# A change to a kernel

A Trainium2 kernel in Tile. Each change is traced through the code before it is run; then its result is given, and at the end why.

## The inputs

From the reference program:

~~~python
kernel_name = 'mk_gnn_preln_d2_gnn_r8_57db95'
~~~

The reference program's inputs, by name, type and shape:

~~~text
x: float32 [12500, 64]
src: int32 [200000]
dst: int32 [200000]
edge_attr_2: float32 [200000, 2]
edge_attr_64: float32 [200000, 64]
L0_gnn_u: float32 [1, 64]
L0_gnn_W1: float32 [128, 128]
L0_gnn_b1: float32 [128]
L0_gnn_W2: float32 [128, 64]
L0_gnn_b2: float32 [64]
L1_gnn_W_fc: float32 [64, 64]
L1_gnn_W_attn: float32 [1, 386]
L1_gnn_W_edge: float32 [2, 2]
L1_gnn_W_e2n: float32 [64, 2]
L1_gnn_W_m1: float32 [64, 64]
L1_gnn_W_m2: float32 [64, 64]
~~~

## The kernel

This version passes the check below. Parts that the changes do not touch are left out, as marked.

~~~python
from contextlib import ExitStack
import numpy as np
import concourse.bass as bass
import concourse.tile as tile
from concourse import mybir
from concourse._compat import with_exitstack
from concourse.masks import make_identity
F32 = mybir.dt.float32
F16 = mybir.dt.float16
BF16 = mybir.dt.bfloat16
I32 = mybir.dt.int32
AF = mybir.ActivationFunctionType
ALU = mybir.AluOpType
AX = mybir.AxisListType
PSUM = bass.MemoryType.PSUM
DRAM = bass.MemoryType.DRAM
P = 128
N = 12500
E = 200000
D = 64
H = 98
NP = P * H
T = 1563
EP = P * T
NTAB = NP + P
KT = 4
G4 = 4
C0 = 4
NEG = -1.0e38
MAGIC = 12582912.0
EPS = 1e-5
WN = 5
WG = 16
SG = WN * WG
R = 96
GB = R // WG
WB = 4
NBLK = 7
H1 = -(-(N - NBLK * R * WN) // P)
H2 = H - H1
N0 = P * H1
WC = WN * H
C1 = 32
ECAP = E * N0 // N + 1250
TA = -(-ECAP // P)
EPA = P * TA
GR = 8
ELOW = (E * N0 // N - 1250) // GR * GR
NR = (E - ELOW) // GR + 1
PADW = P + GR
W0 = 261
R1 = 68
WSC = 1024.0
def bc(ap, shape):
    return ap.to_broadcast(list(shape))
@with_exitstack
def gnn_kernel(ctx, tc, x, src, dstx, ea2, ea64, W1, b1, W2, b2, WfcT, wattn, Wedge, We2nT, Wm1, Wm2, pw, out,
               dbg=None):
    nc = tc.nc
    V, S, PE, PL, SY = nc.vector, nc.scalar, nc.tensor, nc.gpsimd, nc.sync
    cp = ctx.enter_context(tc.tile_pool(name="const", bufs=1))
    dr = ctx.enter_context(tc.tile_pool(name="dram", bufs=1, space=DRAM))
    def nodes(t):
        return (t[:N0, :].rearrange("(p h) f -> p h f", p=P), t[N0:NP, :].rearrange("(p h) f -> p h f", p=P))
    def part(views, c0, c1):
        return views[0][:, c0:c1, :] if c1 <= H1 else views[1][:, c0 - H1 : c1 - H1, :]
    tabs = [dr.tile([NTAB, 65], F32, name=f"tab{k}") for k in range(KT)]
    ztab = dr.tile([NTAB, 66], F32, name="ztab")
    etab = dr.tile([NTAB, 1], F32, name="etab")
    dE = dr.tile([EP + NP, 1], F32, name="dE")
    states = dr.tile([EPA + P, R1], F32, name="states")
    srcw = dr.tile([NR, P], I32, name="srcw")
    ea2w = dr.tile([NR, 2 * P], F32, name="ea2w")
    recd = dr.tile([NBLK * R, 4 * P], F32, name="recd")
    opd = dr.tile([NBLK * R // WB, P, WB * P], BF16, name="opd")
    ptd = dr.tile([NBLK * R // WB, P, WB * P], BF16, name="ptd")
    numt = dr.tile([NTAB, 65], F32, name="numt")
    attt = dr.tile([NTAB, 2], F32, name="attt")
    fst = dr.tile([NTAB, R1], F32, name="fst")
    tabv = [nodes(t) for t in tabs]
    zv, ev_ = nodes(ztab), nodes(etab)
    zs = cp.tile([P, H, 66], F32, name="zs")
    hT = cp.tile([P, NBLK, R], BF16, name="hT")
    cT = cp.tile([P, NBLK, R], F16, name="cT")
    cnt = cp.tile([P, H], F32, name="cnt")
    deg = cp.tile([P, H, 2], F32, name="deg")
    dsc = cp.tile([P, H1], I32, name="dsc")
    fin = cp.tile([P, H1], I32, name="fin")
    has = cp.tile([P, H1], F32, name="has")
    xn = cp.tile([P, H, D], F32, name="xn")
    NC0 = -(-T // W0)
    bad = cp.tile([P, NC0 + 1 + 2 * NBLK], F32, name="bad")
    badi = cp.tile([1, 1], I32, name="badi")
    V.memset(bad, 0.0)
    mid = ExitStack()
    mp = mid.enter_context(tc.tile_pool(name="mid", bufs=1))
    xbt = mp.tile([D, H, P], F32, name="xbt")
    l0 = ExitStack()
    l0.enter_context(tc.manual_schedule(engines={mybir.EngineType.SP}))
    lp = l0.enter_context(tc.tile_pool(name="l0", bufs=1))
    srci = lp.tile([P, T], I32, name="srci")
    sv0 = src[:EP].rearrange("(p t) -> p t", p=P)
    T0 = 64
    SY.dma_start(srci[:, :T0], sv0[:, :T0])
    pwt = cp.tile([P, 2], F32, name="pwt")
    SY.dma_start(pwt, pw)
    zero = zs.rearrange("p h f -> p (h f)")
    NZ = NTAB * 65 // P
    V.memset(zero, 0.0)
    def clear(k, pieces=4):
        tv = tabs[k].rearrange("(p h) f -> p (h f)", p=P)
        for c in range(pieces):
            a, b = NZ * c // pieces, NZ * (c + 1) // pieces
            SY.dma_start(tv[:, a:b], zero[:, a:b])
    NX = 12
    xbufs = [lp.tile([P, C0, 66], F32, name=f"xb{i}") for i in range(NX)]
    ea = ea64.rearrange("p (t f) -> p t f", f=D)
    def load(c):
        if c * C0 < T:
            w = min(C0, T - c * C0)
            SY.dma_start(xbufs[c % NX][:, :w, :D], ea[:, c * C0 : c * C0 + w, :])
    load(0)
    clear(0)
    load(1)
    load(2)
    clear(1)
    SY.dma_start(srci[:, T0:], sv0[:, T0:])
    for c in range(3, 6):
        load(c)
    clear(2)
    for c in range(6, 9):
        load(c)
    clear(3)
    for c in range(9, NX - 1):
        load(c)
    tab_of = [0] * 6 + [0, 1] * 6 + [0, 1, 2] * 6
    tab_of += [t % KT for t in range(T - len(tab_of))]
    ident = cp.tile([P, P], F32, name="ident")
    make_identity(nc, ident)
    tp = cp.tile([P, 1], F32, name="tp")
    PL.iota(tp, pattern=[[0, 1]], base=0, channel_multiplier=1, allow_small_or_imprecise_dtypes=True)
    io = cp.tile([P, P], F32, name="io")
    PL.iota(io, pattern=[[1, P]], base=0, channel_multiplier=0, allow_small_or_imprecise_dtypes=True)
    io490 = cp.tile([P, WC], F16, name="io490")
    PL.iota(io490, pattern=[[1, WC]], base=0, channel_multiplier=0, allow_small_or_imprecise_dtypes=True)
    for t in xbufs:
        V.memset(t[:, :, 64:65], 1.0)
        V.tensor_copy(t[:, :, 65:66], bc(pwt[:, None, 0:1], [P, C0, 1]))
    srcf = lp.tile([P, T], F32, name="srcf")
    V.tensor_copy(srcf[:, :T0], srci[:, :T0])
    trash = cp.tile([P, 1], F32, name="trash")
    V.tensor_scalar(trash, tp, float(NP), None, op0=ALU.add)
    iob = cp.tile([P, P], BF16, name="iob")
    V.tensor_copy(iob, io)
    idb = cp.tile([P, P], BF16, name="idb")
    V.tensor_copy(idb, ident)
    eps = cp.tile([P, 1], F32, name="eps")
    V.memset(eps, EPS)
    b2b = cp.tile([P, D], F32, name="b2b")
    w1s = cp.tile([P, P], F32, name="w1s")
    b1s = cp.tile([P, 1], F32, name="b1s")
    w2s = cp.tile([P, D], F32, name="w2s")
    wz = cp.tile([P, 67], F32, name="wz")
    vb = cp.tile([P, 2], F32, name="vb")
    mb = cp.tile([P, 2, D], F32, name="mb")
    mv = cp.tile([2, 2, D], F32, name="mv")
    w2c = cp.tile([P, D], F32, name="w2c")
    b2c = cp.tile([P, D], F32, name="b2c")
    def weights(wp_, ps0):
        SY.dma_start(b2b, bc(b2[None, :], [P, D]))
        SY.dma_start(w1s, W1)
        SY.dma_start(b1s, b1[:, None])
        SY.dma_start(w2s, W2)
        V.memset(wz, 0.0)
        V.memset(wz[D:, 66:67], 1.0 / D)
        SY.dma_start(wz[:D, :D], WfcT)
        blks = wp_.tile([D, 6], F32, name="blks")
        SY.dma_start(blks, wattn[0, : 6 * D].rearrange("(k f) -> f k", f=D))
        we = wp_.tile([2, 1], F32, name="we")
        SY.dma_start(we, wattn[0, 6 * D :][:, None])
        wed = wp_.tile([2, 2], F32, name="wed")
        SY.dma_start(wed, Wedge)
        we2 = wp_.tile([2, D], F32, name="we2")
        SY.dma_start(we2, We2nT)
        wm = wp_.tile([D, 2, D], F32, name="wm")
        SY.dma_start(wm[:, 0, :], Wm1)
        SY.dma_start(wm[:, 1, :], Wm2)
        yield 0.0
        yield 3.0
        red = wp_.tile([P, 2], F32, name="red")
        V.tensor_reduce(red[:, 0:1], w2s, axis=AX.X, op=ALU.add)
        V.tensor_scalar(red[:, 0:1], red[:, 0:1], 1.0 / D, None, op0=ALU.mult)
        V.tensor_scalar(w2c, w2s, red[:, 0:1], None, op0=ALU.subtract)
        V.tensor_reduce(red[:, 1:2], b2b, axis=AX.X, op=ALU.add)
        V.tensor_scalar(red[:, 1:2], red[:, 1:2], 1.0 / D, None, op0=ALU.mult)
        V.tensor_scalar(b2c, b2b, red[:, 1:2], None, op0=ALU.subtract)
        yield 1.0
        pt = ps0.tile([P, 512], F32, name="ptx")
        PE.transpose(pt[:D, :D], wz[:D, :D], ident[:D, :D])
        wfn = wp_.tile([D, D], F32, name="wfn")
        V.tensor_copy(wfn, pt[:D, :D])
        yield 3.0
        pq = ps0.tile([P, 512], F32, name="ptx")
        PE.matmul(pq[:D, 0:1], wfn, blks[:, 0:1], start=True, stop=True)
        PE.matmul(pq[:D, 1:2], wfn, blks[:, 3:4], start=True, stop=True)
        V.tensor_copy(wz[:D, D : D + 2], pq[:D, 0:2])
        yield 3.0
        pr = ps0.tile([P, 512], F32, name="ptx")
        PE.matmul(pr[:, 0:2], bc(we, [2, P]), wed, start=True, stop=True)
        PE.matmul(pr[:, 64:128], bc(wed[:, 0:1], [2, P]), we2, start=True, stop=True)
        PE.matmul(pr[:, 128:192], bc(wed[:, 1:2], [2, P]), we2, start=True, stop=True)
        V.tensor_copy(vb, pr[:, 0:2])
        V.tensor_copy(mb.rearrange("p a b -> p (a b)"), pr[:, 64:192])
        yield 3.0
        pw_ = ps0.tile([P, 512], F32, name="ptx")
        for k in range(2):
            PE.matmul(pw_[:2, k * D : (k + 1) * D], blks[:, k + 1 :: 3], wm[:, k, :], start=True, stop=True)
        V.tensor_copy(mv.rearrange("p a b -> p (a b)"), pw_[:2, : 2 * D])
        yield 3.0
    dpf = lp.tile([P, T], BF16, name="dpf")
    dhf = lp.tile([P, T], BF16, name="dhf")
    wp = l0.enter_context(tc.tile_pool(name="l0w", bufs=3))
    wq = l0.enter_context(tc.tile_pool(name="win", bufs=1))
    psr = l0.enter_context(tc.tile_pool(name="psr", bufs=2, space=PSUM))
    psy = l0.enter_context(tc.tile_pool(name="psy", bufs=2, space=PSUM))
    psh = l0.enter_context(tc.tile_pool(name="psh", bufs=1, space=PSUM))
    psx = l0.enter_context(tc.tile_pool(name="psx", bufs=3, space=PSUM))
    def place(pp, hh, v, tmp):
        m, b = tmp
        V.tensor_scalar(m, v, float(N0), None, op0=ALU.is_ge)
        V.tensor_scalar(b, v, 1.0 / H2, (0.5 - N0) / H2 - 0.5, op0=ALU.mult, op1=ALU.add)
        V.tensor_scalar(b, b, MAGIC, MAGIC, op0=ALU.add, op1=ALU.subtract)
        V.tensor_scalar(hh, v, 1.0 / H1, 0.5 / H1 - 0.5, op0=ALU.mult, op1=ALU.add)
        V.tensor_scalar(hh, hh, MAGIC, MAGIC, op0=ALU.add, op1=ALU.subtract)
        V.tensor_tensor(b, b, hh, op=ALU.subtract)
        V.tensor_tensor(b, b, m, op=ALU.mult)
        V.tensor_tensor(pp, b, hh, op=ALU.add)
        V.scalar_tensor_tensor(v, hh, -float(H1), v, op0=ALU.mult, op1=ALU.add)
        V.tensor_scalar(hh, hh, float(H1 - H2), float(H1 - N0), op0=ALU.mult, op1=ALU.add)
        V.tensor_tensor(hh, hh, m, op=ALU.mult)
        V.tensor_tensor(v, v, hh, op=ALU.add)
        V.scalar_tensor_tensor(v, b, -float(H2), v, op0=ALU.mult, op1=ALU.add)
    hist = psh.tile([P, 512], F32, name="hist")
    def side():
        yield from weights(wq, psx)
        SY.dma_start(xn[:, :H1, :], x[:N0, :].rearrange("(p h) f -> p h f", p=P))
        SY.dma_start(xn[:, H1:, :], x[N0:, :].rearrange("(p h) f -> p h f", p=P))
        for c in range(0, T, W0):
            w = min(W0, T - c)
            di = wq.tile([P, W0 + 1], I32, name="di0")
            a = dstx[c : c + 1]
            SY.dma_start(di[:, : w + 1], bass.AP(tensor=a.tensor, offset=a.offset, ap=[[T, P], [1, w + 1]]))
            vx = wq.tile([P, W0 + 1], F32, name="plx")
            v = vx[:, 1:]
            m, b, hh, pp = (wq.tile([P, W0], F32, name=f"pl{i}") for i in range(4))
            if c == 0:
                V.tensor_copy(srcf[:, T0:], srci[:, T0:])
# ... lines 258 to 261 left out
            V.tensor_copy(dpf[:, c : c + w], pp[:, :w])
            V.tensor_copy(dhf[:, c : c + w], v[:, :w])
            yield 5.0
        for t in range(T):
            op = wp.tile([P, P], BF16, name="op")
            V.tensor_scalar(op, iob, dpf[:, t : t + 1], None, op0=ALU.is_equal)
            oh = wp.tile([P, H], BF16, name="oh")
            V.tensor_scalar(oh, iob[:, :H], dhf[:, t : t + 1], None, op0=ALU.is_equal)
            PE.matmul(hist[:, :H], op, oh, start=(t == 0), stop=(t == T - 1))
            yield 0.32
        V.tensor_copy(cnt, hist[:, :H])
        tot = wq.tile([P, 4], F32, name="tot")
        V.tensor_reduce(tot[:, 0:1], cnt[:, :H1], axis=AX.X, op=ALU.add)
        V.tensor_reduce(tot[:, 1:2], cnt[:, H1:], axis=AX.X, op=ALU.add)
        tri = wq.tile([P, 2, P], F32, name="tri")
# ... lines 277 to 279 left out
        pb = psx.tile([P, 512], F32, name="ptx")
# ... lines 281 to 284 left out
        ends = wq.tile([P, H], F32, name="ends")
        ones = wq.tile([P, H], F32, name="ones")
# ... lines 287 to 291 left out
        el = wq.tile([P, 1], F32, name="el")
        V.memset(el, float(E))
        S.dma_start(etab[NP:, :], el)
        f = wq.tile([P, H1], F32, name="f")
        V.tensor_scalar(f, ends[:, :H1], -1.0, 0.0, op0=ALU.add, op1=ALU.max)
        V.tensor_scalar(fin, f, float(EPA - 1), None, op0=ALU.min)
        none = wq.tile([P, H1], F32, name="none")
        PL.iota(none, pattern=[[1, H1]], base=EP, channel_multiplier=H1, allow_small_or_imprecise_dtypes=True)
        V.tensor_tensor(f, ends[:, :H1], cnt[:, :H1], op=ALU.subtract)
        V.tensor_tensor(f, f, none, op=ALU.subtract)
        V.tensor_scalar(has, cnt[:, :H1], 0.0, None, op0=ALU.is_gt)
        V.tensor_tensor(f, f, has, op=ALU.mult)
        V.tensor_tensor(dsc, f, none, op=ALU.add)
        V.tensor_copy(deg[:, :, 1], cnt)
        V.tensor_scalar(bad[:, NC0 : NC0 + 1], ends[:, H1 - 1 : H1], float(EPA), None, op0=ALU.is_gt)
        yield 4.0
        for b in range(NBLK):
            n0 = N0 + b * R * WN
            en = wq.tile([R, 6], F32, name="en", bufs=2)
            S.dma_start(en[:, 0:1], etab[n0 - 1 : n0 - 1 + R * WN, :].rearrange("(r w) o -> r (w o)", w=WN)[:, 0:1])
            S.dma_start(en[:, 1:], etab[n0 : n0 + R * WN, :].rearrange("(r w) o -> r (w o)", w=WN))
            wr = wq.tile([R, 2], F32, name="wr", bufs=2)
# ... lines 314 to 320 left out
            ri = wq.tile([R, 1], I32, name="ri", bufs=2)
            V.tensor_scalar(ri, wr[:, 0:1], float(NR - 1), None, op0=ALU.min)
            sw = wq.tile([R, P], I32, name="sw")
            PL.indirect_dma_start(out=sw, out_offset=None, in_=srcw, in_offset=bass.IndirectOffsetOnAxis(ap=ri, axis=0))
            ew = wq.tile([R, 2 * P], F32, name="ew")
            PL.indirect_dma_start(out=ew, out_offset=None, in_=ea2w, in_offset=bass.IndirectOffsetOnAxis(ap=ri, axis=0))
            yield 1.0
            rec = wq.tile([R, 4, P], F32, name="rec")
            dl = rec[:, 0, :]
# ... lines 330 to 336 left out
            S.dma_start(recd[b * R : (b + 1) * R, :], rec.rearrange("r a e -> r (a e)"))
            yield 2.0
            pl = [wq.tile([R, P], F32, name=f"w{i}") for i in range(5)]
            V.tensor_copy(pl[0], sw)
# ... lines 341 to 346 left out
            px = psx.tile([P, 512], F32, name="ptx")
            for i, a in enumerate((2, 0, 3)):
                PE.transpose(px[:, i * R : (i + 1) * R], pl[a], ident[:R, :R])
            pT = wq.tile([P, R], F32, name="pT", bufs=2)
            S.copy(pT, px[:, :R])
            S.copy(hT[:, b, :], px[:, R : 2 * R])
            S.copy(cT[:, b, :], px[:, 2 * R : 3 * R])
            yield 4.0
            for i0 in range(0, R, WB):
                os = wq.tile([P, WB, P], BF16, name="os", bufs=3)
                ps = wq.tile([P, WB, P], BF16, name="ps", bufs=3)
                for i in range(WB):
                    V.tensor_scalar(os[:, i, :], iob, pT[:, i0 + i : i0 + i + 1], None, op0=ALU.is_equal)
                px = psx.tile([P, 512], F32, name="ptx")
                for i in range(WB):
                    PE.matmul(px[:, i * P : (i + 1) * P], os[:, i, :], idb, start=True, stop=True)
                S.copy(ps.rearrange("p a b -> p (a b)"), px[:, : WB * P])
                k = (b * R + i0) // WB
                S.dma_start(opd[k], os.rearrange("p a b -> p (a b)"))
                S.dma_start(ptd[k], ps.rearrange("p a b -> p (a b)"))
                yield 0.65
        bm = wq.tile([P, 2], F32, name="bm")
        V.tensor_reduce(bm[:, 0:1], bad, axis=AX.X, op=ALU.max)
        px = psx.tile([P, 512], F32, name="ptx")
        PE.transpose(px[:1, :P], bm[:, 0:1], ident)
        V.tensor_reduce(bm[:1, 1:2], px[:1, :P], axis=AX.X, op=ALU.max)
        V.tensor_scalar(badi, bm[:1, 1:2], 0.0, None, op0=ALU.is_gt)
    LNW = 7
    def norm():
        for c0 in range(0, H, LNW):
            w = LNW
            xs = xn[:, c0 : c0 + w, :]
            mn = wp.tile([P, w], F32, name="ln_m", bufs=2)
            V.tensor_reduce(mn, xs, axis=AX.X, op=ALU.add)
            V.tensor_scalar(mn, mn, 1.0 / D, None, op0=ALU.mult)
            xc = wp.tile([P, w, D], F32, name="ln_c", bufs=2)
            V.tensor_tensor(xc, xs, bc(mn[:, :, None], [P, w, D]), op=ALU.subtract)
            sq = wp.tile([P, w, D], F32, name="ln_s", bufs=2)
            S.activation(sq, xc, AF.Square)
            yield 1.5
            vr = wp.tile([P, w], F32, name="ln_v", bufs=2)
            V.tensor_reduce(vr, sq, axis=AX.X, op=ALU.add)
            S.activation(vr, vr, AF.Sqrt, bias=eps, scale=1.0 / D)
            V.reciprocal(vr, vr)
            S.activation(sq, xc, AF.Relu)
            V.tensor_tensor(zs[:, c0 : c0 + w, :D], sq, bc(vr[:, :, None], [P, w, D]), op=ALU.mult)
            V.tensor_tensor(xc, xc, bc(b2c[:, None, :], [P, w, D]), op=ALU.add)
            yield 2.0
            for j in range(0, w, 4):
                k = min(4, w - j)
                pt = psx.tile([P, 512], F32, name="ptx")
                for i in range(k):
                    PE.transpose(pt[:D, i * P : (i + 1) * P], xc[:, j + i, :], ident)
                S.copy(xbt[:, c0 + j : c0 + j + k, :].rearrange("p h n -> p (h n)"), pt[:D, : k * P])
    def spread():
        z1 = wq.tile([P, 256], F32, name="z1")
        V.memset(z1, 0.0)
        SY.dma_start(ztab[NP:, :], z1[:, :66])
        SY.dma_start(states[EPA:, :], z1[:, :R1])
        left = NP - N0 - NBLK * R * WN
        if left > 0:
            SY.dma_start(numt[NP - left : NP, :], z1[:left, :65])
            SY.dma_start(attt[NP - left : NP, :], z1[:left, :2])
        dv = dE[:EPA, :].rearrange("(p t) o -> p (t o)", p=P)
        for c in range(0, TA, 256):
            w = min(256, TA - c)
            SY.dma_start(dv[:, c : c + w], z1[:, :w])
        yield
        step = 512
        for r in range(0, NR, step):
            n = min(step, NR - r)
            a = src[ELOW + GR * r : ELOW + GR * r + 1]
            SY.dma_start(srcw[r : r + n, :], bass.AP(tensor=a.tensor, offset=a.offset, ap=[[GR, n], [1, P]]))
            a = ea2[2 * (ELOW + GR * r) : 2 * (ELOW + GR * r) + 1]
            yield
            SY.dma_start(ea2w[r : r + n, :], bass.AP(tensor=a.tensor, offset=a.offset, ap=[[2 * GR, n], [1, 2 * P]]))
            yield
    groups = [(t, min(G4, T - t)) for t in range(0, T, G4)]
    NGR = len(groups)
    sides = side()
    norms = norm()
    spr = spread()
    kept = {}
    def g_rows(g):
        t0, w = groups[g]
        pr = psr.tile([P, G4, P], F32, name="pr")
        for i in range(w):
            PE.transpose(pr[:, i, :], bc(srcf[:, t0 + i : t0 + i + 1], [P, P]), ident)
        kept[g, "r"] = pr
    def g_same(g):
        t0, w = groups[g]
        pr = kept.pop((g, "r"))
        same = wp.tile([P, G4, P], F32, name="same")
        V.tensor_tensor(same[:, :w], pr[:, :w], bc(srcf[:, t0 : t0 + w, None], [P, w, P]), op=ALU.is_equal)
        kept[g, "s"] = same
    def g_sum(g):
        t0, w = groups[g]
        same = kept.pop((g, "s"))
        xb = xbufs[(t0 // C0) % NX]
        py = psy.tile([P, G4, 66], F32, name="py")
        for i in range(w):
            PE.matmul(py[:, i, :], same[:, i, :], xb[:, (t0 + i) % C0, :], start=True, stop=True)
        y = wp.tile([P, G4, 66], F32, name="y", bufs=5)
        S.copy(y[:, :w].rearrange("p a b -> p (a b)"), py[:, :w].rearrange("p a b -> p (a b)"))
        kept[g, "y"] = y
    def g_add(g):
        t0, w = groups[g]
        y = kept.pop((g, "y"))
        ix = wp.tile([P, G4], F32, name="ix", bufs=4)
        V.tensor_scalar(ix[:, :w], y[:, :w, 65], pwt[:, 1:2], None, op0=ALU.is_lt)
        V.scalar_tensor_tensor(ix[:, :w], srcf[:, t0 : t0 + w], trash, ix[:, :w], op0=ALU.subtract, op1=ALU.mult)
        ixi = wp.tile([P, G4], I32, name="ixi", bufs=5)
        V.tensor_scalar(ixi[:, :w], ix[:, :w], trash, None, op0=ALU.add)
        for i in range(w):
            PL.indirect_dma_start(
                out=tabs[tab_of[t0 + i]], out_offset=bass.IndirectOffsetOnAxis(ap=ixi[:, i : i + 1], axis=0),
                in_=y[:, i, :65], in_offset=None, compute_op=ALU.add)
    owed = 0.0
    done_side = done_norm = False
    for gi in range(NGR + 3):
        for lag, f in ((0, g_rows), (1, g_same), (2, g_sum), (3, g_add)):
            if 0 <= gi - lag < NGR:
                f(gi - lag)
        if gi + NX - 1 - 2 < NGR and gi >= 2:
            load(gi - 2 + NX - 1)
        if gi >= 10:
            next(spr, None)
        if gi < 3:
            continue
        owed += 2.9
        while owed > 0 and not (done_side and done_norm):
            if not done_norm and (gi % 12 == 11 or done_side) and gi > 24:
                for _ in range(2):
                    c = next(norms, None)
                    done_norm = c is None
                    owed -= c or 0.0
                if not done_side:
                    break
            elif not done_side:
                c = next(sides, None)
                done_side = c is None
                owed -= c or 0.0
            else:
                break
        if done_side:
            owed = 0.0
    for g in (sides, norms, spr):
        for _ in g:
# ... lines 495 to 497 left out
    tpool = m2.enter_context(tc.tile_pool(name="tabin", bufs=3))
    gp = m2.enter_context(tc.tile_pool(name="grp", bufs=3))
    psA = m2.enter_context(tc.tile_pool(name="psA", bufs=2, space=PSUM))
    psB = m2.enter_context(tc.tile_pool(name="psB", bufs=1, space=PSUM))
    psC = m2.enter_context(tc.tile_pool(name="psC", bufs=2, space=PSUM))
    psD = m2.enter_context(tc.tile_pool(name="psD", bufs=2, space=PSUM))
    psE = m2.enter_context(tc.tile_pool(name="psE", bufs=1, space=PSUM))
    scat = []
    ca = [(c, min(4, H1 - c)) for c in range(0, H1, 4)]
    cb = [(c, min(4, H - c)) for c in range(H1, H, 4)]
    cols = []
    while ca or cb:
        cols += ca[:2] + cb[:1]
        ca, cb = ca[2:], cb[1:]
    def st_load(g):
        c0, w = cols[g]
        parts = []
        for k in range(KT):
            tk = tpool.tile([P, 4, 65], F32, name=f"tk{k}")
            (SY if k % 2 == 0 else S).dma_start(tk[:, :w], part(tabv[k], c0, c0 + w))
            parts.append(tk)
        kept[g, "parts"] = parts
    def st_cat(g):
        c0, w = cols[g]
# ... lines 522 to 524 left out
        cat = gp.tile([P, 4, P], F32, name="cat")
        S.copy(cat[:, :w, :D], zs[:, c0 : c0 + w, :D])
        V.tensor_tensor(cat[:, :w, D:], q[0][:, :w, :D], q[2][:, :w, :D], op=ALU.add)
        V.tensor_tensor(deg[:, c0 : c0 + w, 0:1], q[0][:, :w, D:], q[2][:, :w, D:], op=ALU.add)
        pa = psA.tile([P, 512], F32, name="pa")
        for i in range(w):
            PE.transpose(pa[:, i * P : (i + 1) * P], cat[:, i, :], ident)
        h_ = gp.tile([P, 512], F32, name="h_")
        S.copy(h_[:, : w * P], pa[:, : w * P])
        kept[g, "h"] = h_
    def st_w1(g):
        c0, w = cols[g]
        n = w * P
        pb = psB.tile([P, 512], F32, name="pb")
        PE.matmul(pb[:, :n], w1s, kept.pop((g, "h"))[:, :n], start=True, stop=True)
        h1 = gp.tile([P, 512], F32, name="h1")
        S.activation(h1[:, :n], pb[:, :n], AF.Relu, bias=b1s)
        kept[g, "h1"] = h1
    def st_w2(g):
        c0, w = cols[g]
        n = w * P
        h1 = kept.pop((g, "h1"))
        pc = psC.tile([P, 512], F32, name="pc")
        PE.matmul(pc[:D, :n], w2c, h1[:, :n], start=True, stop=True)
        px = psE.tile([P, 4, D], F32, name="px")
        for i in range(w):
            PE.matmul(px[:, i, :], h1[:, i * P : (i + 1) * P], w2s, start=True, stop=True)
        xc = gp.tile([D, 512], F32, name="xc")
        V.tensor_tensor(xc[:, :n], pc[:D, :n], xbt[:, c0 : c0 + w, :].rearrange("p h n -> p (h n)"), op=ALU.add)
        q = gp.tile([P, 512], F32, name="q")
# ... lines 555 to 559 left out
    def st_z(g):
        c0, w = cols[g]
        q = kept.pop((g, "q"))
        pz = psD.tile([P, 4, P], F32, name="pz")
# ... lines 564 to 566 left out
        rs = gp.tile([P, 4], F32, name="rs")
# ... lines 568 to 578 left out
    NG = len(cols)
# ... lines 580 to 589 left out
    ep = ctx.enter_context(tc.tile_pool(name="edge", bufs=1))
    gt = ctx.enter_context(tc.tile_pool(name="gath", bufs=4))
    st = ctx.enter_context(tc.tile_pool(name="small", bufs=3))
    psf = ctx.enter_context(tc.tile_pool(name="psF", bufs=1, space=PSUM))
    src1 = src[:EPA].rearrange("(p t) -> p t", p=P)
    ea21 = ea2[: 2 * EPA].rearrange("(p t c) -> p t c", p=P, c=2)
    base = ep.tile([P, TA], F32, name="base")
    flag = ep.tile([P, TA], BF16, name="flag")
    sing = ep.tile([P, 4], F32, name="sing")
    fixi = ep.tile([P, 1], I32, name="fixi")
    kcol = ep.tile([P, 1], F32, name="kcol")
    carry = [ep.tile([P, R1], F32, name=f"carry{i}") for i in range(2)]
# ... lines 602 to 608 left out
    def fetch1(ci):
        if ci < len(chunks):
            t0, w = chunks[ci]
            si = gt.tile([P, C1], I32, name="si")
            SY.dma_start(si[:, :w], src1[:, t0 : t0 + w])
            e2 = gt.tile([P, C1, 2], F32, name="e2")
            SY.dma_start(e2[:, :w, :], ea21[:, t0 : t0 + w, :])
            ids[ci] = si, e2
    def gather(ci):
        if ci >= len(chunks):
            return
        t0, w = chunks[ci]
        g = gt.tile([P, C1 + 1, R1], F32, name="g")
        for i in range(w):
            PL.indirect_dma_start(
                out=g[:, i + 1, :66], out_offset=None, in_=ztab,
                in_offset=bass.IndirectOffsetOnAxis(ap=ids[ci][0][:, i : i + 1], axis=0))
        gs[ci] = g
# ... lines 627 to 629 left out
    ini = st.tile([P, 66], F32, name="ini", bufs=1)
    ine = st.tile([P, 1], F32, name="ine", bufs=1)
    d0 = st.tile([P, 1], I32, name="d0", bufs=1)
# ... lines 633 to 638 left out
    mq = mo.enter_context(tc.tile_pool(name="mom", bufs=1))
    mw = mo.enter_context(tc.tile_pool(name="momw", bufs=2))
    pm = mo.enter_context(tc.tile_pool(name="psM", bufs=1, space=PSUM))
    pmu = pm.tile([P, 512], F32, name="pmu")
    for h in range(H):
        PE.matmul(pmu[:2, :D], deg[:, h, :], zs[:, h, :D], start=(h == 0), stop=(h == H - 1))
    mu = mq.tile([2, D], F32, name="mu")
    S.activation(mu, pmu[:2, :D], AF.Copy, scale=1.0 / E)
    mub = mq.tile([P, D], F32, name="mub")
    pmb = pm.tile([P, 512], F32, name="pmb")
    PE.matmul(pmb[:, :D], bc(ident[:2, 1:2], [2, P]), mu, start=True, stop=True)
    V.tensor_copy(mub, pmb[:, :D])
    pk = pm.tile([P, 512], F32, name="pk")
    MB = 7
    for c0 in range(0, H, MB):
        sc = mw.tile([P, MB, 3, D], F32, name="sc")
# ... lines 655 to 661 left out
    ms = mq.tile([2, 3, D], F32, name="ms")
    S.activation(ms.rearrange("p a b -> p (a b)"), pk[:2, : 3 * D], AF.Copy, scale=1.0 / E)
    df_, mk = ms[:, 0, :], ms[:, 1:, :]
    dt = mq.tile([2, 2, D], F32, name="dt")
# ... lines 666 to 671 left out
    sg = mq.tile([2, 2, D], F32, name="sg")
    S.activation(sg, mk, AF.Sign)
    V.tensor_tensor(mk, mk, sg, op=ALU.mult)
# ... lines 675 to 678 left out
    V.tensor_tensor(mk, mk, sg, op=ALU.mult)
    V.tensor_tensor(mk, mk, mv, op=ALU.mult)
    ks = mq.tile([2, 1], F32, name="ks")
    V.tensor_reduce(ks, mk.rearrange("p a b -> p (a b)"), axis=AX.X, op=ALU.add)
    on1 = mq.tile([2, P], F32, name="on1")
# ... lines 684 to 686 left out
    s3 = ep.tile([P, 3, H], BF16, name="s3")
    sr = mq.tile([P, 2, H], F32, name="sr")
# ... lines 689 to 695 left out
    eq = mq.tile([P, TA], F32, name="eq")
    df = mq.tile([P, TA], F32, name="df")
    di = mq.tile([P, TA], I32, name="di")
    dpi = mq.tile([P, TA], I32, name="dpi")
    SY.dma_start(di, dstx[1 : EPA + 1].rearrange("(p t) -> p t", p=P))
    S.dma_start(dpi, dstx[:EPA].rearrange("(p t) -> p t", p=P))
    V.tensor_copy(df, di)
    V.tensor_tensor(eq, df, dpi, op=ALU.is_equal)
    V.tensor_scalar(flag, eq, 1.0, -NEG, op0=ALU.subtract, op1=ALU.mult)
    V.tensor_tensor_scan(base, eq, base, ini[:, 65:66], op0=ALU.mult, op1=ALU.add)
    V.tensor_scalar(base, base, kcol, None, op0=ALU.add)
    V.tensor_copy(sing[:, 0:1], eq[:, 0:1])
    V.tensor_tensor(sing[:, 1:2], df[:, 0:1], df[:, TA - 1 : TA], op=ALU.is_equal)
    V.tensor_tensor(sing[:, 1:2], sing[:, 1:2], sing[:, 0:1], op=ALU.mult)
    lim = mq.tile([P, 4], F32, name="lim")
# ... lines 711 to 720 left out
    ap_ = win.enter_context(tc.tile_pool(name="amat", bufs=2))
    aw = win.enter_context(tc.tile_pool(name="aw", bufs=3))
    ar_ = win.enter_context(tc.tile_pool(name="arow", bufs=1))
    psg = win.enter_context(tc.tile_pool(name="psg", bufs=2, space=PSUM))
    psw = win.enter_context(tc.tile_pool(name="psw", bufs=3, space=PSUM))
    pso = win.enter_context(tc.tile_pool(name="pso", bufs=1, space=PSUM))
    pst = win.enter_context(tc.tile_pool(name="pst", bufs=1, space=PSUM))
    wts = {}
    def logits(b):
        sT = ar_.tile([P, R], F32, name="sT", bufs=2)
        junk = ar_.tile([P, H], BF16, name="junk")
        pend = []
        def select():
            i, g, j = pend.pop(0)
            V.scalar_tensor_tensor(junk, iob[:, :H], hT[:, b, i : i + 1], g[:, j * H : (j + 1) * H],
                                   op0=ALU.is_equal, op1=ALU.mult, accum_out=sT[:, i : i + 1])
        pts = {}
        def fetch(k):
            if k < R // WB:
                pts[k] = aw.tile([P, WB, P], BF16, name="pts", bufs=4)
                SY.dma_start(pts[k].rearrange("p a b -> p (a b)"), ptd[b * R // WB + k])
# ... lines 742 to 744 left out
        for i in range(R):
            j = i % WB
            if j == 0:
                fetch(i // WB + 2)
                g = psg.tile([P, 512], F32, name="pg")
            for k in range(3):
                PE.matmul(g[:, j * H : (j + 1) * H], pts[i // WB][:, j, :], s3[:, k, :], start=(k == 0), stop=(k == 2))
            pend.append((i, g, j))
            if len(pend) > 3:
                select()
            yield
        while pend:
            select()
        wts[b, "s"] = sT
    def softmax(b):
        n0 = N0 + b * R * WN
        sT = wts.pop((b, "s"))
        rec = ar_.tile([R, 4, P], F32, name="rec1")
        SY.dma_start(rec.rearrange("r a e -> r (a e)"), recd[b * R : (b + 1) * R, :])
        d5 = ar_.tile([R, 2, WN], F32, name="d5", bufs=2)
        SY.dma_start(d5[:, 0, :], ztab[n0 : n0 + R * WN, 65:66].rearrange("(r w) o -> r (w o)", w=WN))
        V.tensor_scalar(d5[:, 0, :], d5[:, 0, :], kcol[:R], None, op0=ALU.add)
        ps = pst.tile([P, 512], F32, name="pst_")
        PE.transpose(ps[:R, :P], sT, ident)
        a = ar_.tile([R, P], F32, name="arow_a")
        V.tensor_tensor(a, ps[:R, :P], rec[:, 1, :], op=ALU.add)
        mk = ar_.tile([R, WN, P], F32, name="mk5")
        for w in range(WN):
            V.tensor_scalar(mk[:, w, :], rec[:, 0, :], float(w), None, op0=ALU.is_equal)
        tm = ar_.tile([R, WN, P], F32, name="tm5")
        t1 = ar_.tile([R, P], F32, name="arow_t")
        V.tensor_tensor(tm, mk, bc(d5[:, 0, :, None], [R, WN, P]), op=ALU.mult)
        V.tensor_reduce(t1, tm.rearrange("r w e -> r e w"), axis=AX.X, op=ALU.add)
        V.tensor_tensor(a, a, t1, op=ALU.add)
        V.scalar_tensor_tensor(a, a, 0.01, a, op0=ALU.mult, op1=ALU.max)
# ... lines 780 to 784 left out
        V.tensor_tensor(a, a, t1, op=ALU.subtract)
        V.tensor_scalar(a, a, 0.0, None, op0=ALU.min)
        S.activation(a, a, AF.Exp)
        PE.transpose(ps[:, P : P + R], a, ident[:R, :R])
        w16 = ar_.tile([P, 2, R], F16, name="w16")
        wf = ar_.tile([P, 2, R], F32, name="wf", bufs=2)
        V.tensor_scalar(wf[:, 1, :], ps[:, P : P + R], WSC, None, op0=ALU.mult)
        V.tensor_copy(w16[:, 0, :], wf[:, 1, :])
        V.tensor_copy(wf[:, 0, :], w16[:, 0, :])
# ... lines 794 to 796 left out
        at = ar_.tile([R, WN, 2], F32, name="at", bufs=2)
# ... lines 798 to 802 left out
    def sums(b):
        wf = wts[b, "w"]
        ops = {}
        def fetch(k):
            if k < R // WB:
                ops[k] = aw.tile([P, WB, P], BF16, name="ops", bufs=4)
                SY.dma_start(ops[k].rearrange("p a b -> p (a b)"), opd[b * R // WB + k])
        fetch(0)
        fetch(1)
        prep, pend = {}, []
        def product(i):
            W, hd = prep.pop(i)
            pw3 = psw.tile([P, 512], F32, name="pw3")
            for k in range(2):
                PE.matmul(pw3[:, :WC], W[:, k, :], hd, start=(k == 0), stop=(k == 1))
            pend.append((i, pw3))
        def evac():
            i, pw3 = pend.pop(0)
            q = i % WG
            if q == 0:
                wts["A"] = ap_.tile([P, H, SG], F32, name="A")
            A = wts["A"]
            S.copy(A[:, :, q * WN : (q + 1) * WN], pw3[:, :WC].rearrange("p (h w) -> p h w", w=WN))
            if q < WG - 1:
                return
            gg = (b * R + i) // WG
            po = pso.tile([P, 512], F32, name="po")
            def prod(h):
                PE.matmul(po[:SG, :65], A[:, h, :], zs[:, h, :65], start=(h == 0), stop=(h == H - 1))
            def outp():
                o = aw.tile([SG, 65], F32, name="onum")
                S.activation(o, po[:SG, :65], AF.Copy, scale=1.0 / WSC)
                SY.dma_start(numt[N0 + gg * SG : N0 + (gg + 1) * SG, :], o)
            for h in range(H):
                late.append(lambda h=h: prod(h))
            late.append(outp)
        for i in range(R + 4):
            if i < R:
                if i % WB == 0:
                    fetch(i // WB + 2)
                W = aw.tile([P, 2, P], F16, name="W", bufs=4)
                for k in range(2):
                    S.activation(W[:, k, :], ops[i // WB][:, i % WB, :], AF.Copy, scale=wf[:, k, i : i + 1])
                hd = aw.tile([P, WC], F16, name="hd", bufs=4)
                V.tensor_scalar(hd, io490, cT[:, b, i : i + 1], None, op0=ALU.is_equal)
                prep[i] = W, hd
# ... lines 849 to 855 left out
            if i < R:
                yield
    def windows():
        for _ in logits(0):
            yield
        softmax(0)
        yield
        for b in range(NBLK):
            a = sums(b)
            c = logits(b + 1) if b + 1 < NBLK else iter(())
            for _ in a:
                next(c, None)
                yield
            for _ in c:
                pass
            if b + 1 < NBLK:
                softmax(b + 1)
                yield
        while late:
            late.pop(0)()
    NU = R + 1 + NBLK * R + NBLK - 1
# ... lines 877 to 883 left out
    def advance(frac):
        nonlocal made
        while made < NU * frac:
            if next(units, 0) == 0:
                break
            made += 1
    for ci, (t0, w) in enumerate(chunks):
# ... lines 891 to 896 left out
        u = st.tile([P, C1], F32, name="u")
# ... lines 898 to 900 left out
        att = st.tile([P, C1], F32, name="att")
        V.scalar_tensor_tensor(att[:, :w], u[:, :w], 0.01, u[:, :w], op0=ALU.mult, op1=ALU.max)
        M = st.tile([P, C1 + 1], F32, name="M")
# ... lines 904 to 909 left out
        ar = st.tile([P, 2, C1 + 1], F32, name="ar")
# ... lines 911 to 914 left out
        ex = st.tile([P, 2, C1 + 1], F32, name="ex")
# ... lines 916 to 934 left out
    fp = ctx.enter_context(tc.tile_pool(name="fix", bufs=1))
    K = 67
    pf = psf.tile([P, 512], F32, name="pf")
    pt = pf[:, : 3 * P].rearrange("p (a b) -> p a b", a=3)
    fl = fp.tile([P, 1], F32, name="fl")
# ... lines 940 to 943 left out
    tr = fp.tile([K, 3, P], F32, name="tr")
    V.tensor_copy(tr.rearrange("p a b -> p (a b)"), pt[:K, :3, :].rearrange("p a b -> p (a b)"))
    mu_ = fp.tile([K, P + 1], F32, name="mu_")
    V.memset(mu_[:, 0:1], NEG)
    V.tensor_tensor_scan(mu_[:, 1:], tr[:, 2, :], tr[:, 1, :], NEG, op0=ALU.add, op1=ALU.max)
    fx = fp.tile([K, 2, P], F32, name="fx")
# ... lines 950 to 954 left out
    up = fp.tile([K, P + 1], F32, name="up")
# ... lines 956 to 960 left out
    rowf = fp.tile([P, R1], F32, name="rowf")
    PL.indirect_dma_start(out=rowf, out_offset=None, in_=states,
                          in_offset=bass.IndirectOffsetOnAxis(ap=fixi, axis=0))
    cf = fp.tile([P, 8], F32, name="cf")
# ... lines 965 to 974 left out
    op_ = ctx.enter_context(tc.tile_pool(name="outp", bufs=2))
    ov = (out[:N0, :].rearrange("(p h) f -> p h f", p=P), out[N0:NP, :].rearrange("(p h) f -> p h f", p=P))
    nv, av = nodes(numt), nodes(attt)
    def finish(c0, w, num, at, den):
        o = op_.tile([P, 7, D], F32, name="o")
        o2 = op_.tile([P, 7, D], F32, name="o2")
        V.tensor_tensor(o[:, :w], bc(at[:, :, 0:1], [P, w, D]), bc(mb[:, 0:1, :], [P, w, D]), op=ALU.mult)
        V.tensor_tensor(o2[:, :w], bc(at[:, :, 1:2], [P, w, D]), bc(mb[:, 1:2, :], [P, w, D]), op=ALU.mult)
        V.tensor_tensor(o[:, :w], o[:, :w], num, op=ALU.add)
        V.tensor_tensor(o[:, :w], o[:, :w], o2[:, :w], op=ALU.add)
        V.tensor_tensor(o[:, :w], o[:, :w], bc(den[:, :, None], [P, w, D]), op=ALU.mult)
        V.tensor_tensor(o[:, :w], o[:, :w], xn[:, c0 : c0 + w, :], op=ALU.add)
        SY.dma_start(part(ov, c0, c0 + w), o[:, :w])
    for c0 in range(H1, H, 7):
        w = min(7, H - c0)
        r = op_.tile([P, 7, 65], F32, name="rw")
        SY.dma_start(r[:, :w], part(nv, c0, c0 + w))
        a = op_.tile([P, 7, 2], F32, name="ra")
        SY.dma_start(a[:, :w], part(av, c0, c0 + w))
        rc = op_.tile([P, 7], F32, name="rcw")
# ... lines 995 to 997 left out
    for c0 in range(0, H1, 7):
        w = min(7, H1 - c0)
        r = op_.tile([P, 7, R1], F32, name="r")
# ... lines 1001 to 1003 left out
        rc = op_.tile([P, 7], F32, name="rc")
# ... lines 1005 to 1007 left out
    with tc.If(nc.values_load(badi[0:1, 0:1], min_val=0, max_val=1)):
        with tc.tile_pool(name="any", bufs=2) as qp, tc.tile_pool(name="psAny", bufs=1, space=PSUM) as qs:
            z0 = qp.tile([P, 11, R1], F32, name="z0", bufs=1)
# ... lines 1011 to 1014 left out
            with tc.For_i(0, T, 1) as t:
                si = qp.tile([P, 2], I32, name="qsi")
                SY.dma_start(si[:, 0:1], sv0[:, bass.ds(t, 1)])
                SY.dma_start(si[:, 1:2], dstx[1:].rearrange("(p t) -> p t", p=P)[:, bass.ds(t, 1)])
                e2 = qp.tile([P, 1, 2], F32, name="qe2")
                SY.dma_start(e2, ea2[: 2 * EP].rearrange("(p t c) -> p t c", p=P, c=2)[:, bass.ds(t, 1), :])
                zr = qp.tile([P, 66], F32, name="qzr")
                PL.indirect_dma_start(out=zr, out_offset=None, in_=ztab,
                                      in_offset=bass.IndirectOffsetOnAxis(ap=si[:, 0:1], axis=0))
                zd = qp.tile([P, 66], F32, name="qzd")
                PL.indirect_dma_start(out=zd, out_offset=None, in_=ztab,
                                      in_offset=bass.IndirectOffsetOnAxis(ap=si[:, 1:2], axis=0))
                old = qp.tile([P, R1], F32, name="qold")
                PL.indirect_dma_start(out=old, out_offset=None, in_=fst,
                                      in_offset=bass.IndirectOffsetOnAxis(ap=si[:, 1:2], axis=0))
                a = qp.tile([P, 6], F32, name="qa")
# ... lines 1031 to 1036 left out
                pq = qs.tile([P, 512], F32, name="pq")
                PE.transpose(pq[:, :P], bc(a[:, 5:6], [P, P]), ident)
                PE.transpose(pq[:, P : 2 * P], bc(a[:, 0:1], [P, P]), ident)
                same = qp.tile([P, 2, P], F32, name="qsame")
# ... lines 1041 to 1044 left out
                new = qp.tile([P, R1], F32, name="qnew")
# ... lines 1046 to 1049 left out
                y = qp.tile([P, R1], F32, name="qy")
# ... lines 1051 to 1053 left out
                ps = qs.tile([P, 512], F32, name="pqs")
# ... lines 1055 to 1059 left out
            for c0 in list(range(0, H1, 7)) + list(range(H1, H, 7)):
                w = min(7, (H1 if c0 < H1 else H) - c0)
                r = qp.tile([P, 7, R1], F32, name="qr")
                SY.dma_start(r[:, :w], part(fv, c0, c0 + w))
                rc = qp.tile([P, 7], F32, name="qrc")
# ... lines 1065 to 1067 left out
_INS = ["x", "src", "dstx", "ea2", "ea64", "W1", "b1", "W2", "b2", "WfcT", "wattn", "Wedge", "We2nT", "Wm1", "Wm2", "pw"]
OUT = (NP, D)
# ... lines 1070 to 1087 left out
def kernel(**inputs):
# ... lines 1089 to 1093 left out
    for name in _INS:
        arrays[f"in_{name}"] = a[name]
        args.append(nc.dram_tensor(f"in_{name}", a[name].shape, mybir.dt.from_np(a[name].dtype), kind="ExternalInput").ap())
    args.append(nc.dram_tensor("out_0", OUT, F32, kind="ExternalOutput").ap())
# ... lines 1098 to 1102 left out
~~~

## The check

Each version is built for the chip and then run in the instruction-level simulator with its race detector on. The run must end, and the outputs must be finite and agree with the reference within bounds. A version can fail by a data race, a semaphore race, a deadlock, NaN or inf, wrong values, a read of memory that it has not written, or a refusal by the build. The simulator fills memory that was never written with NaN and refuses most reads of bytes that still belong to an earlier tile. Tile gives a tile its slot at its first write; tiles of one tag take their slots in the order in which the code first writes them, while other ready work may be reordered; a deadlock over slots is found when the kernel is built.

## Change 1, to the kernel above

~~~diff
--- before.py
+++ after.py
@@ -8,6 +8,7 @@
 F32 = mybir.dt.float32
 F16 = mybir.dt.float16
 BF16 = mybir.dt.bfloat16
+F8 = mybir.dt.float8e4
 I32 = mybir.dt.int32
 AF = mybir.ActivationFunctionType
 ALU = mybir.AluOpType
@@ -48,8 +49,11 @@
 ELOW = (E * N0 // N - 1250) // GR * GR
 NR = (E - ELOW) // GR + 1
 PADW = P + GR
+COST_H, COST_O, COST_D = 0.16, 0.65, 0.65
+RATE = 2.3
 W0 = 261
 R1 = 68
+DBG = 1
 WSC = 1024.0
 def bc(ap, shape):
     return ap.to_broadcast(list(shape))
@@ -72,8 +76,9 @@
     srcw = dr.tile([NR, P], I32, name="srcw")
     ea2w = dr.tile([NR, 2 * P], F32, name="ea2w")
     recd = dr.tile([NBLK * R, 4 * P], F32, name="recd")
-    opd = dr.tile([NBLK * R // WB, P, WB * P], BF16, name="opd")
-    ptd = dr.tile([NBLK * R // WB, P, WB * P], BF16, name="ptd")
+    opd = dr.tile([NBLK * R // WB, P, WB * P // 4], F32, name="opd")
+    ptd = dr.tile([NBLK * R // WB, P, WB * P // 4], F32, name="ptd")
+    hdd = dr.tile([NBLK * R // 2, P, 2 * WC // 4], F32, name="hdd")
     numt = dr.tile([NTAB, 65], F32, name="numt")
     attt = dr.tile([NTAB, 2], F32, name="attt")
     fst = dr.tile([NTAB, R1], F32, name="fst")
@@ -81,7 +86,6 @@
     zv, ev_ = nodes(ztab), nodes(etab)
     zs = cp.tile([P, H, 66], F32, name="zs")
     hT = cp.tile([P, NBLK, R], BF16, name="hT")
-    cT = cp.tile([P, NBLK, R], F16, name="cT")
     cnt = cp.tile([P, H], F32, name="cnt")
     deg = cp.tile([P, H, 2], F32, name="deg")
     dsc = cp.tile([P, H1], I32, name="dsc")
@@ -106,12 +110,13 @@
     SY.dma_start(pwt, pw)
     zero = zs.rearrange("p h f -> p (h f)")
     NZ = NTAB * 65 // P
-    V.memset(zero, 0.0)
-    def clear(k, pieces=4):
+    ZP = 20
+    V.memset(zero[:, : NZ // ZP + 1], 0.0)
+    def clear(k, c0, c1):
         tv = tabs[k].rearrange("(p h) f -> p (h f)", p=P)
-        for c in range(pieces):
-            a, b = NZ * c // pieces, NZ * (c + 1) // pieces
-            SY.dma_start(tv[:, a:b], zero[:, a:b])
+        for c in range(c0, c1):
+            a, b = NZ * c // ZP, NZ * (c + 1) // ZP
+            SY.dma_start(tv[:, a:b], zero[:, : b - a])
     NX = 12
     xbufs = [lp.tile([P, C0, 66], F32, name=f"xb{i}") for i in range(NX)]
     ea = ea64.rearrange("p (t f) -> p t f", f=D)
@@ -120,20 +125,21 @@
             w = min(C0, T - c * C0)
             SY.dma_start(xbufs[c % NX][:, :w, :D], ea[:, c * C0 : c * C0 + w, :])
     load(0)
-    clear(0)
+    clear(0, 0, ZP)
     load(1)
+    clear(1, 0, ZP)
     load(2)
-    clear(1)
-    SY.dma_start(srci[:, T0:], sv0[:, T0:])
-    for c in range(3, 6):
+    load(3)
+    clear(2, 0, ZP)
+    load(4)
+    load(5)
+    load(6)
+    clear(3, 0, ZP)
+    for c in range(7, NX - 1):
         load(c)
-    clear(2)
-    for c in range(6, 9):
-        load(c)
-    clear(3)
-    for c in range(9, NX - 1):
-        load(c)
-    tab_of = [0] * 6 + [0, 1] * 6 + [0, 1, 2] * 6
+    for c in range(T0, T, 375):
+        SY.dma_start(srci[:, c : min(c + 375, T)], sv0[:, c : min(c + 375, T)])
+    tab_of = [0] * 3 + [0, 1] * 2 + [0, 1, 2] * 2
     tab_of += [t % KT for t in range(T - len(tab_of))]
     ident = cp.tile([P, P], F32, name="ident")
     make_identity(nc, ident)
@@ -218,7 +224,7 @@
         V.tensor_copy(mv.rearrange("p a b -> p (a b)"), pw_[:2, : 2 * D])
         yield 3.0
     dpf = lp.tile([P, T], BF16, name="dpf")
-    dhf = lp.tile([P, T], BF16, name="dhf")
+    dhf = lp.tile([P, T], F32, name="dhf")
     wp = l0.enter_context(tc.tile_pool(name="l0w", bufs=3))
     wq = l0.enter_context(tc.tile_pool(name="win", bufs=1))
     psr = l0.enter_context(tc.tile_pool(name="psr", bufs=2, space=PSUM))
@@ -243,8 +249,9 @@
     hist = psh.tile([P, 512], F32, name="hist")
     def side():
         yield from weights(wq, psx)
-        SY.dma_start(xn[:, :H1, :], x[:N0, :].rearrange("(p h) f -> p h f", p=P))
-        SY.dma_start(xn[:, H1:, :], x[N0:, :].rearrange("(p h) f -> p h f", p=P))
+        for c in list(range(0, H1, 8)) + list(range(H1, H, 8)):
+            e = min(c + 8, H1 if c < H1 else H)
+            SY.dma_start(xn[:, c:e, :], part(nodes(x), c, e))
         for c in range(0, T, W0):
             w = min(W0, T - c)
             di = wq.tile([P, W0 + 1], I32, name="di0")
@@ -253,8 +260,6 @@
             vx = wq.tile([P, W0 + 1], F32, name="plx")
             v = vx[:, 1:]
             m, b, hh, pp = (wq.tile([P, W0], F32, name=f"pl{i}") for i in range(4))
-            if c == 0:
-                V.tensor_copy(srcf[:, T0:], srci[:, T0:])
             V.tensor_copy(vx[:, : w + 1], di[:, : w + 1])
             V.scalar_tensor_tensor(m[:, :w], vx[:, :w], 0.0, v[:, :w], op0=ALU.add, op1=ALU.is_gt,
                                    accum_out=bad[:, c // W0 : c // W0 + 1])
@@ -265,10 +270,11 @@
         for t in range(T):
             op = wp.tile([P, P], BF16, name="op")
             V.tensor_scalar(op, iob, dpf[:, t : t + 1], None, op0=ALU.is_equal)
-            oh = wp.tile([P, H], BF16, name="oh")
-            V.tensor_scalar(oh, iob[:, :H], dhf[:, t : t + 1], None, op0=ALU.is_equal)
-            PE.matmul(hist[:, :H], op, oh, start=(t == 0), stop=(t == T - 1))
-            yield 0.32
+            oh = wp.tile([P, 2, H], BF16, name="oh")
+            S.activation(oh[:, 0, :], iob[:, :H], AF.Abs, bias=dhf[:, t : t + 1], scale=-1.0)
+            S.activation(oh[:, 1, :], oh[:, 0, :], AF.Relu, bias=1.0, scale=-1.0)
+            PE.matmul(hist[:, :H], op, oh[:, 1, :], start=(t == 0), stop=(t == T - 1))
+            yield COST_H
         V.tensor_copy(cnt, hist[:, :H])
         tot = wq.tile([P, 4], F32, name="tot")
         V.tensor_reduce(tot[:, 0:1], cnt[:, :H1], axis=AX.X, op=ALU.add)
@@ -350,21 +356,29 @@
             pT = wq.tile([P, R], F32, name="pT", bufs=2)
             S.copy(pT, px[:, :R])
             S.copy(hT[:, b, :], px[:, R : 2 * R])
-            S.copy(cT[:, b, :], px[:, 2 * R : 3 * R])
+            cT = wq.tile([P, R], F32, name="cT", bufs=2)
+            S.copy(cT, px[:, 2 * R : 3 * R])
             yield 4.0
             for i0 in range(0, R, WB):
-                os = wq.tile([P, WB, P], BF16, name="os", bufs=3)
-                ps = wq.tile([P, WB, P], BF16, name="ps", bufs=3)
+                os = wq.tile([P, WB, P], F8, name="os", bufs=3)
+                ps = wq.tile([P, WB, P], F8, name="ps", bufs=3)
                 for i in range(WB):
-                    V.tensor_scalar(os[:, i, :], iob, pT[:, i0 + i : i0 + i + 1], None, op0=ALU.is_equal)
+                    V.tensor_scalar(os[:, i, :], iob, pT[:, i0 + i : i0 + i + 1], None, op0=ALU.is_equal, saturate=False)
                 px = psx.tile([P, 512], F32, name="ptx")
                 for i in range(WB):
                     PE.matmul(px[:, i * P : (i + 1) * P], os[:, i, :], idb, start=True, stop=True)
-                S.copy(ps.rearrange("p a b -> p (a b)"), px[:, : WB * P])
+                S.copy(ps.rearrange("p a b -> p (a b)"), px[:, : WB * P], saturate=False)
                 k = (b * R + i0) // WB
-                S.dma_start(opd[k], os.rearrange("p a b -> p (a b)"))
-                S.dma_start(ptd[k], ps.rearrange("p a b -> p (a b)"))
-                yield 0.65
+                S.dma_start(opd[k], os.rearrange("p a b -> p (a b)").bitcast(F32))
+                S.dma_start(ptd[k], ps.rearrange("p a b -> p (a b)").bitcast(F32))
+                yield COST_O
+                for i in range(0, WB, 2):
+                    hd = wq.tile([P, 2 * WC], F8, name="hd8", bufs=3)
+                    for j in range(2):
+                        V.tensor_scalar(hd[:, j * WC : (j + 1) * WC], io490, cT[:, i0 + i + j : i0 + i + j + 1], None,
+                                        op0=ALU.is_equal, saturate=False)
+                    S.dma_start(hdd[(b * R + i0 + i) // 2], hd.bitcast(F32))
+                    yield COST_D
         bm = wq.tile([P, 2], F32, name="bm")
         V.tensor_reduce(bm[:, 0:1], bad, axis=AX.X, op=ALU.max)
         px = psx.tile([P, 512], F32, name="ptx")
@@ -412,7 +426,7 @@
             w = min(256, TA - c)
             SY.dma_start(dv[:, c : c + w], z1[:, :w])
         yield
-        step = 512
+        step = 256
         for r in range(0, NR, step):
             n = min(step, NR - r)
             a = src[ELOW + GR * r : ELOW + GR * r + 1]
@@ -471,9 +485,12 @@
             load(gi - 2 + NX - 1)
         if gi >= 10:
             next(spr, None)
-        if gi < 3:
+        if 6 <= gi < 10:
+            c = T0 + 375 * (gi - 6)
+            V.tensor_copy(srcf[:, c : min(c + 375, T)], srci[:, c : min(c + 375, T)])
+        if gi < 10:
             continue
-        owed += 2.9
+        owed += RATE
         while owed > 0 and not (done_side and done_norm):
             if not done_norm and (gi % 12 == 11 or done_side) and gi > 24:
                 for _ in range(2):
@@ -490,6 +507,7 @@
                 break
         if done_side:
             owed = 0.0
+            print("side done", gi, NGR) if DBG and 0 else None
     for g in (sides, norms, spr):
         for _ in g:
             pass
@@ -737,8 +755,8 @@
         pts = {}
         def fetch(k):
             if k < R // WB:
-                pts[k] = aw.tile([P, WB, P], BF16, name="pts", bufs=4)
-                SY.dma_start(pts[k].rearrange("p a b -> p (a b)"), ptd[b * R // WB + k])
+                pts[k] = aw.tile([P, WB, P], F8, name="pts", bufs=4)
+                SY.dma_start(pts[k].rearrange("p a b -> p (a b)").bitcast(F32), ptd[b * R // WB + k])
         fetch(0)
         fetch(1)
         g = None
@@ -805,10 +823,17 @@
         ops = {}
         def fetch(k):
             if k < R // WB:
-                ops[k] = aw.tile([P, WB, P], BF16, name="ops", bufs=4)
-                SY.dma_start(ops[k].rearrange("p a b -> p (a b)"), opd[b * R // WB + k])
+                ops[k] = aw.tile([P, WB, P], F8, name="ops", bufs=4)
+                SY.dma_start(ops[k].rearrange("p a b -> p (a b)").bitcast(F32), opd[b * R // WB + k])
+        hds = {}
+        def fetchh(k):
+            if k < R // 2:
+                hds[k] = aw.tile([P, 2 * WC], F8, name="hds", bufs=5)
+                SY.dma_start(hds[k].bitcast(F32), hdd[b * R // 2 + k])
         fetch(0)
         fetch(1)
+        fetchh(0)
+        fetchh(1)
         prep, pend = {}, []
         def product(i):
             W, hd = prep.pop(i)
@@ -843,9 +868,9 @@
                 W = aw.tile([P, 2, P], F16, name="W", bufs=4)
                 for k in range(2):
                     S.activation(W[:, k, :], ops[i // WB][:, i % WB, :], AF.Copy, scale=wf[:, k, i : i + 1])
-                hd = aw.tile([P, WC], F16, name="hd", bufs=4)
-                V.tensor_scalar(hd, io490, cT[:, b, i : i + 1], None, op0=ALU.is_equal)
-                prep[i] = W, hd
+                if i % 2 == 0:
+                    fetchh(i // 2 + 2)
+                prep[i] = W, hds[i // 2][:, i % 2 * WC : (i % 2 + 1) * WC]
             for _ in range(-(-H // (WG - 3))):
                 if late:
                     late.pop(0)()
~~~

### Trace

**Step 1. The hunks in order.**
- `F8`, `COST_*`, `RATE` and `DBG` are constants.
- `opd` and `ptd` become F32 with rows of 128 words. `hdd` [336, P, 245] is new.
- The const `cT` goes.
- `zero` is memset only in its first `NZ // ZP + 1` columns, and `clear` runs in 20 pieces.
- Prologue loads and clears are reordered, `srci` arrives in 375-column pieces, and the written-out start of `tab_of` is shorter.
- `dhf` becomes F32, and `xn` loads in groups of 8 columns.
- The `srcf` copy moves out of `side` to groups 6 to 9.
- `oh` becomes [P, 2, H], made by two ScalarE activations.
- `cT` is now F32 in `wq`. `os`, `ps` and `hd8` are F8. `hd8` goes to `hdd`.
- `spread` uses step 256. Side work starts at `gi` 10 at rate 2.3.
- `pts`, `ops` and `hds` are F8 loads, and `fetchh` is new.

**Step 2. Clearing.** NTAB = 12544 + 128 = 12672, so NZ = 99·65 = 6435. The memset covers 6435//20 + 1 = 322 columns. Piece 0 is 0..321, piece 1 is 321..643 (322 wide), and piece 19 is 6113..6435 (322 wide). No piece exceeds 322. All four calls use `(k, 0, ZP)`, so each table is covered to 6435.

**Step 3. Does anything still need the rest of `zs` zeroed?** `norm` writes `zs[:, c0 : c0 + w, :D]` for 14 groups of 7, which is all 98. Column 64 is read as `zs[:, h, :65]` in `prod`. The writer of columns 64 and 65 is not among the printed lines; `st_z` is partly left out. Column 64 feeds the numerator table's 65th column, where a leftover zero would be of no use, so the old memset is an unlikely sole writer. This cannot be closed further on the printed lines.

**Step 4. Prologue loads.** Loads are 0, then 1, 2, 3, 4, 5, 6, then 7..10, all 11 once. At `gi` = 2 the loop issues load(11), and at 3 load(12) into `xbufs[0]`, after `g_sum(0)` was traced at 2. SP is in manual order, but none of the early DMAs waits on a later one. No cycle appears.

**Step 5. `srcf`.** The pieces of `srci` start at 64, 439, 814 and 1189, the last ending at 1563. Copies at `gi` 6, 7, 8, 9 use the same starts and `min(c + 375, T)`. The first read past column 63 is `g_rows(16)`, at `gi` 16. In group 6 the reads are columns 24..27, from the early copy. The first reader comes after its writer.

**Step 6. `tab_of`.** 3 + 4 + 6 = 13 entries, then 1550 more; the total is T. All updates are adds, and each table is cleared before its adds through the tracked DRAM tile. Which table takes a column does not change the sum over KT tables.

**Step 7. Histogram.** `oh[:, 0]` = |dhf − j|, from j in 0..97 and an integer `dhf`; bf16 holds small integers exactly. `Relu(1 − a)` is 1 at a = 0 and 0 for any integer a ≥ 1, even if a large a is rounded. The bias `dhf[:, t:t+1]` is a [P,1] fp32 operand. The Trainium skill's ScalarE page puts relu and abs in every table set, so no switch is added. `bias=1.0` is a constant that the builder must accept; nothing printed contradicts it. `hist` keeps its bank and its start/stop flags.

**Step 8. `xn`.** Starts are 0..64 by 8 (ending at 72 = H1), then 72, 80, 88, 96 (ending at 98). For 64..72 `part` takes view 0. For 72..80 it takes view 1, columns 0..8. No piece straddles. The first `norms` call is at `gi` 35. Side work then has had about 25·2.3 = 57 units against 16 for the weights, so `b2c` and the `xn` loads are traced.

**Step 9. Is `srcw` complete before its gather?** NR = (200000 − 146200)/8 + 1 = 6726, giving 27 pieces and 54 yields plus one, from `gi` 10 to about 65. The gather follows placement (30 units) and 1563·0.16 = 250 units of histogram, past `gi` 120. The writers are traced first.

**Step 10. fp8 values and shapes.** 0 and 1 are exact. `os` has 512 bytes per partition, bitcast to 128 F32, matching `opd`. `hd8` has 980 bytes, giving 245 words, matching 2·490/4. The DMAs are F32 to F32, with no cast, so they are legal on the SP and ACT queues. `io490` in F16 is exact to 489. `cT` in F32 matches the same integers. The slice at byte 490 of `hds` has 1-byte elements and may start anywhere, by the skill's SBUF page.

**Step 11. Matmul operands.** `os` F8 with `idb` BF16, `pts` F8 with `s3` BF16, and `W` F16 with `hds` F8 are mixed but all non-fp32. The Trainium skill does not say whether such a mix is refused. The skill has fp8 without DoubleRow running as one element per cell. The builder's acceptance of `saturate=False` on `tensor_scalar` and `copy` is likewise unseen. These are the main build risks.

**Step 12. `hds` slots.** At i = 10 `fetchh(7)` reuses the slot of k = 2, which served i = 4 and 5. `W` has four slots written one per i, so `product` likely trails by at most 3; products 4 and 5 would then be traced by i = 8. At i = 0 the tiles are k = 0, 1, 2. At i = 94 `fetchh(49)` is refused by `k < R // 2`. The last index used is 47. Five slots suffice, although the calling lines are left out.

**Step 13. DRAM index.** The write is `(b*R + i0 + i)//2` with i in {0, 2}. The read is `b*R//2 + k`, holding i = 2k and 2k+1 in halves j = 0, 1. The layouts agree, and the last row is 335 of 336.

**Step 14. Space in the first phase.** `dhf` adds 3136 bytes, `hd8` 2976, `cT` 768 against 1344 removed, and `oh` about 600; `os` and `ps` give back 3072. Net growth is about 3 KB. A sum of the printed tiles is about 60096 (const) + 50176 + 34624 + 21024 + 24960 = 190880 bytes, against about 212992. About 22 KB remains for unseen tiles. The later phase shrinks: `pts` and `ops` save 4096, and `hds` takes 4960 for the old 3968. PSUM is untouched at 2+2+1+3 = 8 banks.

**Step 15. Weighing.** Coverage, ordering, slots and values all close on printed lines. The riskiest new access is the `hds` read in `product`, closed by `bufs=5` and `fetchh(i // 2 + 2)`. What remains open is builder acceptance of mixed fp8 operands and `saturate`, plus the unseen writer of `zs` columns 64 and 65. The forecast is a pass, with a build refusal next in likelihood.

Verdict before the run: it passes the check (chance of passing: 77 in 100).

### Result

The version passed the check.

## Why change 1 passed

A near version produced NaN or inf:

~~~text
NonfiniteError: pr_785 has 65536 nan elements, 100%
~~~

From that version to this one (the hunks that bear on the fault; 6 others are left out):

~~~diff
--- before.py
+++ after.py
@@ -261,6 +261,4 @@
             v = vx[:, 1:]
             m, b, hh, pp = (wq.tile([P, W0], F32, name=f"pl{i}") for i in range(4))
-            if c == 0:
-                V.tensor_copy(srcf[:, T0:], srci[:, T0:])
             V.tensor_copy(vx[:, : w + 1], di[:, : w + 1])
             V.scalar_tensor_tensor(m[:, :w], vx[:, :w], 0.0, v[:, :w], op0=ALU.add, op1=ALU.is_gt,
@@ -488,4 +486,7 @@
         if gi >= 10:
             next(spr, None)
+        if 6 <= gi < 10:
+            c = T0 + 375 * (gi - 6)
+            V.tensor_copy(srcf[:, c : min(c + 375, T)], srci[:, c : min(c + 375, T)])
         if gi < 10:
             continue
~~~

The place most easily broken is the first read of `srcf` past column 63. `g_rows` transposes `srcf[:, t0 + i : t0 + i + 1]`, and group 16 starts at column 64, beyond the early copy `srcf[:, :T0]`.

The near version left the copy of the rest inside `side`, behind `weights`, while side work had moved to `gi` 10. Taking RATE as 2.3 there too (no printed line of the diff changes it; 6 hunks are left out), the yields of `weights` add up to 16 units and use up groups 10 to 15. The copy is then traced at `gi` 16, but after `g_rows(16)`, which runs first in that group. The transposes therefore read columns 64 to 67 before any write. The rule is the check's: memory never written holds NaN. The message fits: `pr` is [P, G4, P], which is 128·4·128 = 65536 elements, all NaN. That this is group 16 is likely, since the message gives no group.

The version that passed copies at `if 6 <= gi < 10:`, with starts 64, 439, 814 and 1189 and the last end at 1563. All are traced before `gi` 16. The older kernel was safe because side work began at `gi` 3 with 2.9 units per group, which brought its copy to `gi` 8.

The F8 to F32 change of the DRAM tiles is not needed to explain this message.

On a chip. No chip run of this version is shown, and a pass in the simulator leaves that open.

The trace in hindsight. The forecast was right. Step 5 decided it: it named `g_rows(16)` and the copies at `gi` 6 to 9.

Step 15 is false in "Coverage, ordering, slots and values all close on printed lines": step 3 left the writer of `zs` columns 64 and 65 open, and step 12 lacked the calling lines of `product`. It also ranked the `hds` read as the riskiest, while the near run broke at the read of `srcf`.

The pass settles, for this build and simulator run, that the fp8 operands beside BF16 and F16, `saturate=False` and `bias=1.0` are accepted, that space suffices, and that the smaller memset leaves no NaN or wrong value. Step 12 inferred how far `product` trails from the four `W` slots; steps 3 and 11 left doubts on unseen lines or builder rules.

To carry over. When a generator of side work is started later or paced more slowly, find each tile that the main loop reads from it, and count the group at which its write is traced against the group of the first read, including the order inside one group.
